# A change to a kernel

A Trainium2 kernel in Tile for eight cores. Each change is traced through the code before it is run; then its result is given, and at the end why.

## The inputs

From the reference program:

~~~python
kernel_name = 'mk_prb_d1_jaxref_r8_6bd542'
~~~

The reference program's inputs, by name, type and shape, before any split over the cores:

~~~text
L0_attn_x: bfloat16 [8, 512, 128]
L0_attn_delta: bfloat16 [128, 2, 1]
L0_attn_alpha: bfloat16 [128, 2, 1]
L0_attn_beta: bfloat16 [128, 2, 1]
L0_attn_gamma: bfloat16 [128, 2]
L0_attn_omega: bfloat16 [128]
L0_ffn_Wg: bfloat16 [4, 128, 4]
L0_ffn_bg: bfloat16 [4, 4]
L0_ffn_W1: bfloat16 [4, 128, 512]
L0_ffn_b1: bfloat16 [4, 512]
L0_ffn_W2: bfloat16 [4, 512, 128]
L0_ffn_b2: bfloat16 [4, 128]
~~~

## The kernel

This version passes the check below.

~~~python
from contextlib import ExitStack
import concourse.bass as bass
from concourse import mybir
from concourse.kernels.custom_comms.operand import get_peer_info
from concourse.libnrt import ArmIdentity
from concourse.masks import make_identity
BF = mybir.dt.bfloat16
F32 = mybir.dt.float32
ALU = mybir.AluOpType
ACTF = mybir.ActivationFunctionType
ENG = mybir.EngineType
P = 128
C = 4
E = 4
J = 4
R = 4
ORDER = (1, 2, 3, 0)
LASTE = ORDER[-1]
ARMS = 128
def input_shard_spec():
    return {"L0_attn_x": (("core_a", "core_b", "hbm"), None, None)}
def rank0_of(arm):
    base = arm.logical - arm.logical % 8
    for k in range(ARMS):
        a = ArmIdentity(k, n=ARMS)
        if a.logical == base:
            return a.pa
    raise AssertionError
def kernel(tc, ins, outs):
    nc = tc.nc
    out = outs[0]
    with ExitStack() as ctx:
        const = ctx.enter_context(tc.sbuf_pool(name="const", bufs=1))
        work = ctx.enter_context(tc.sbuf_pool(name="work", bufs=2))
        hpool = ctx.enter_context(tc.sbuf_pool(name="hpool", bufs=6))
        ps_h = ctx.enter_context(tc.psum_pool(name="ps_h", bufs=4))
        ps_y = ctx.enter_context(tc.psum_pool(name="ps_y", bufs=2))
        ps_c = ctx.enter_context(tc.psum_pool(name="ps_c", bufs=1))
        x_sb = const.tile([P, C, P], BF, name="x_sb")
        xin = ins["L0_attn_x"][0].rearrange("(p c) d -> p c d", c=C)
        w1 = const.tile([P, E, 512], BF, name="w1")
        w2 = const.tile([P, E, J, P], BF, name="w2")
        prm = const.tile([P, 9], BF, name="prm")
        b1 = const.tile([P, E, J], BF, name="b1")
        wg = const.tile([P, R, E], BF, name="wg")
        bgb = const.tile([P, R, E], BF, name="bgb")
        b2r = const.tile([P, P], BF, name="b2r")
        bd = const.tile([P, C, P], BF, name="bd")
        ident = const.tile([P, P], BF, name="ident")
        every = [const.tile([P, 7, 256], BF, name=f"every{h}") for h in range(2)]
        def load_w1(e):
            nc.sync.dma_start(w1[:, e, :], ins["L0_ffn_W1"][e])
        def load_w2(e):
            nc.sync.dma_start(w2[:, e], ins["L0_ffn_W2"][e].rearrange("(p j) h -> p j h", j=J))
        def load_w(e):
            load_w1(e)
            load_w2(e)
        nc.sync.dma_start(x_sb[:, 0:2, :], xin[:, 0:2, :])
        nc.sync.dma_start(x_sb[:, 2:4, :], xin[:, 2:4, :])
        load_w1(ORDER[0])
        nc.sync.dma_start(b1[:], ins["L0_ffn_b1"].rearrange("e (p j) -> p e j", j=J))
        nc.sync.dma_start(prm[:, 0:2], ins["L0_attn_delta"].rearrange("d n o -> d (n o)"))
        nc.sync.dma_start(prm[:, 2:4], ins["L0_attn_alpha"].rearrange("d n o -> d (n o)"))
        nc.sync.dma_start(wg[:], ins["L0_ffn_Wg"].rearrange("r h e -> h r e"))
        nc.sync.dma_start(bgb[:].rearrange("p r e -> p (r e)"), ins["L0_ffn_bg"].rearrange("(o r) e -> o (r e)", o=1).to_broadcast([P, R * E]))
        load_w2(ORDER[0])
        load_w(ORDER[1])
        nc.sync.dma_start(prm[:, 4:6], ins["L0_attn_beta"].rearrange("d n o -> d (n o)"))
        nc.sync.dma_start(prm[:, 6:8], ins["L0_attn_gamma"][:, :])
        nc.sync.dma_start(prm[:, 8:9], ins["L0_attn_omega"].rearrange("(d o) -> d o", o=1))
        warm = const.tile([P, P], BF, name="warm")
        nc.vector.memset(warm[:], 0.0)
        eps = const.tile([P, 1], F32, name="eps")
        nc.vector.memset(eps[:], 1e-5)
        nc.vector.memset(b2r[:], 0.0)
        make_identity(nc, ident[:])
        nc.vector.memset(every[0][:], 0.0)
        nc.gpsimd.memset(every[1][:], 0.0)
        nc.gpsimd.memset(bd[:], 0.0)
        sel = const.tile([P, P], BF, name="sel")
        nc.gpsimd.memset(sel[:], 0.0)
        for g in range(4):
            nc.gpsimd.memset(sel[32 * g : 32 * g + 1, :], 1.0)
        cwpad = const.tile([P, C, 32], BF, name="cwpad")
        nc.gpsimd.memset(cwpad[:], 0.0)
        for g in range(4):
            nc.sync.dma_start(b2r[32 * g : 32 * g + E, :], ins["L0_ffn_b2"][:, :])
        load_w(ORDER[2])
        load_w(ORDER[3])
        cc = ctx.enter_context(tc.collective(replica_groups=[list(range(8))], shared_outs=[every[0][:], every[1][:]], sems=2))
        b1f = const.tile([P, E, J], F32, name="b1f")
        curt = [ps_c.tile([P, 256], F32, name=f"curps{h}") for h in range(2)]
        curps = [t[:] for t in curt]
        base = const.tile([P, C, P], F32, name="base")
        xn = const.tile([P, C, P], BF, name="xn")
        q = const.tile([P, 2], F32, name="q")
        cf = const.tile([P, 3], F32, name="cf")
        sc = const.tile([P, 2, 512], BF, name="sc")
        xt = const.tile([P, P, C], BF, name="xt")
        xt2 = xt[:].rearrange("h p c -> h (p c)")
        ms = tc.manual_schedule(engines={ENG.PE, ENG.Activation, ENG.DVE})
        ctx.enter_context(ms)
        wps = ps_y.tile([P, 4, P], F32, name="wps", tag="y")
        for i in range(8):
            nc.tensor.matmul(wps[:], warm[:], warm[:].rearrange("p (o m) -> p o m", o=1).to_broadcast([P, 4, P]), start=(i == 0), stop=(i == 7), skip_group_check=True)
        gdum = work.tile([P, 1], F32, name="gdum")
        nc.scalar.activation(gdum[:], eps[:], ACTF.Abs_reciprocal_sqrt)
        st = work.tile([P, C, 6], F32, name="st")
        mv = work.tile([P, C, 2], F32, name="mv")
        rstd = work.tile([P, C], F32, name="rstd")
        for half in range(2):
            cs = (2 * half, 2 * half + 1)
            for c in cs:
                nc.vector.bn_stats(st[:, c, :], x_sb[:, c, :])
            for c in cs:
                nc.vector.bn_aggr(mv[:, c, :], st[:, c, :])
            nc.scalar.activation(rstd[:, cs[0] : cs[0] + 2], mv[:, cs[0] : cs[0] + 2, 1], ACTF.Abs_reciprocal_sqrt, bias=eps[:])
        nc.scalar.activation(gdum[:], eps[:], ACTF.Gelu_apprx_tanh)
        def emit_xn(c):
            nc.vector.tensor_scalar(xn[:, c, :], x_sb[:, c, :], mv[:, c, 0:1], rstd[:, c : c + 1], ALU.subtract, ALU.mult)
        curT = None
        def new_cur():
            nonlocal curT
            curT = work.tile([P, 512], BF, name="curT")
        def tr(src_c, half, first=False):
            for i in range(2):
                nc.tensor.matmul(curps[half][:, i * P : (i + 1) * P], src_c(2 * half + i), ident[:], start=(first and i == 0), stop=True, skip_group_check=True)
        def copy_cur(half):
            nc.vector.tensor_copy(curT[:, half * 256 : half * 256 + 256], curps[half])
        def finish_cur(k):
            r, e, j, half, _ = all_units[k]
            sm = [hpool.tile([P, P], BF, name=f"smq{i}") for i in range(2)]
            for i in range(2):
                cs = slice(i * P, i * P + P)
                nc.vector.tensor_tensor(sm[i][:], hmt[k][:, cs], cwb[r][:, half * 256 + i * P : half * 256 + i * P + P], ALU.mult)
            for i in range(2):
                nc.tensor.matmul(curps[half][:, i * P : i * P + P], w2[:, e, j, :], sm[i][:], start=False, stop=True, skip_group_check=True)
            return sm
        new_cur()
        for c in range(C):
            emit_xn(c)
        nc.vector.tensor_copy(b1f[:], b1[:])
        for half in range(2):
            tr(lambda c: xn[:, c, :], half, first=True)
            copy_cur(half)
        all_units = []
        first_e = [(f"F{h}{j}", j, i) for i, h in enumerate("AB") for j in range(J)]
        mid_e = [[(f"{n}{j}", j, None) for j in range(J)] for n in "MN"]
        last_e = [(f"L{h}{j}", j, i) for i, h in enumerate("AB") for j in range(J)]
        all_units = []
        start_e = [(f"F{h}{j}", j, i) for i, h in enumerate("AB") for j in (0, 1)] + [(f"F{j}", j, None) for j in (2, 3)]
        for r in range(R):
            zones = [first_e if r else start_e] + mid_e + [last_e]
            all_units += [(r, ORDER[z], j, half, lab) for z, zone in enumerate(zones) for lab, j, half in zone]
        hps = {}
        ytile = {}
        def cols(half):
            return slice(0, 512) if half is None else slice(half * 256, half * 256 + 256)
        def emit_w1(k):
            r, e, j, half, _ = all_units[k]
            t = ps_h.tile([P, 512], F32, name="h_ps", tag="h")
            n = 512 if half is None else 256
            nc.tensor.matmul(t[:, 0:n], w1[:, e, j::J], curT[:, cols(half)], start=True, stop=True)
            hps[k] = t
        hmt = {}
        cwb = {}
        def emit_act(k):
            r, e, j, half, _ = all_units[k]
            hm = hpool.tile([P, 512], BF, name="hm")
            n = 512 if half is None else 256
            nc.scalar.activation(hm[:, 0:n], hps.pop(k)[:, 0:n], ACTF.Gelu_apprx_tanh, bias=b1f[:, e, j : j + 1])
            hmt[k] = hm
        def emit_scale(k, eng):
            r, e, j, half, _ = all_units[k]
            sm = hpool.tile([P, 256], BF, name="sm")
            eng.tensor_tensor(sm[:], hmt[k][:, 0:256], cwb[r][:, cols(half)], ALU.mult)
            hmt[k] = sm
        def emit_w2(k):
            r, e, j, half, _ = all_units[k]
            hm = hmt[k]
            if e == LASTE and r < R - 1:
                nc.tensor.matmul(curps[half], w2[:, e, j, :], hm[:], start=False, stop=True, skip_group_check=True)
                return
            c0 = 2 * half if half else 0
            for c in range(c0, c0 + (4 if half is None else 2)):
                key = (r, e, c // 2 if e == LASTE else None)
                first = key not in ytile
                if first:
                    ytile[key] = ps_y.tile([P, C, P], F32, name="y_ps", tag="y")
                nc.tensor.matmul(ytile[key][:, c, :], hm[:, (c - c0) * P : (c - c0 + 1) * P], w2[:, e, j, :], start=first, stop=(j == J - 1), skip_group_check=True)
        lgps = {}
        def emit_logits(r, half):
            if half == 0:
                lgps[r] = ps_y.tile([P, C, E], F32, name="lg_ps", tag="y")
            for c in (2 * half, 2 * half + 1):
                nc.tensor.matmul(lgps[r][:, c, :], curT[:, c * P : (c + 1) * P], wg[:, r, :], start=(c == 0), stop=True, skip_group_check=True)
        gate = {}
        def emit_gate1(r):
            lg = work.tile([P, C, E], F32, name="lg")
            nc.vector.tensor_tensor(lg[:], lgps[r][:], bgb[:, r : r + 1, :].to_broadcast([P, C, E]), ALU.add)
            hi = work.tile([P, C, 2], F32, name="hi")
            lo = work.tile([P, C, 2], F32, name="lo")
            nc.vector.tensor_tensor(hi[:], lg[:, :, 0:2], lg[:, :, 2:4], ALU.max)
            nc.vector.tensor_tensor(lo[:], lg[:, :, 0:2], lg[:, :, 2:4], ALU.min)
            m = work.tile([P, C, 4], F32, name="m")
            nc.vector.tensor_tensor(m[:, :, 0], hi[:, :, 0], hi[:, :, 1], ALU.max)
            nc.vector.tensor_tensor(m[:, :, 1], hi[:, :, 0], hi[:, :, 1], ALU.min)
            nc.vector.tensor_tensor(m[:, :, 2], lo[:, :, 0], lo[:, :, 1], ALU.max)
            nc.vector.tensor_tensor(m[:, :, 1], m[:, :, 1], m[:, :, 2], ALU.max)
            nc.vector.tensor_tensor(m[:, :, 2], m[:, :, 0], m[:, :, 1], ALU.add)
            d = work.tile([P, C, E], F32, name="d")
            nc.vector.scalar_tensor_tensor(d[:], lg[:], 2.0, m[:, :, 2:3].to_broadcast([P, C, E]), ALU.mult, ALU.subtract)
            msk = work.tile([P, C, E], F32, name="msk")
            nc.vector.tensor_tensor(msk[:], lg[:], m[:, :, 1:2].to_broadcast([P, C, E]), ALU.is_ge)
            nc.vector.tensor_scalar(msk[:], msk[:], 0.5, None, ALU.mult)
            gate[r] = (d, msk)
        def emit_gate_act(r):
            d, msk = gate[r]
            t = work.tile([P, C, E], F32, name="t")
            nc.scalar.activation(t[:], d[:], ACTF.Tanh, scale=0.5)
            gate[r] = (t, msk)
        def emit_gate2(r):
            t, msk = gate[r]
            cw = work.tile([P, C, E], F32, name="cw")
            nc.vector.scalar_tensor_tensor(cwpad[:, :, 0:E], t[:], 1.0, msk[:], ALU.add, ALU.mult)
            nc.vector.scalar_tensor_tensor(cw[:], t[:], 1.0, msk[:], ALU.add, ALU.mult)
            gate[r] = cw
        def emit_bd():
            ct = work.tile([P, C, 32], BF, name="ct")
            nc.vector.transpose(ct[:], cwpad[:])
            for g in range(4):
                gs = slice(32 * g, 32 * g + 32)
                nc.gpsimd.tensor_copy(bd[gs, :, gs], ct[gs, :, :])
        def emit_b2(half):
            nc.tensor.matmul(curps[half], b2r[:], bd[:, 2 * half : 2 * half + 2, :], start=False, stop=True, skip_group_check=True)
        def emit_cwb(r):
            t = ps_y.tile([P, 512], F32, name="cb_ps", tag="y")
            nc.tensor.matmul(t[:], sel[:], bd[:].rearrange("p c n -> p (c n)"), start=True, stop=True)
            s_ = work.tile([P, 512], BF, name="cwb")
            nc.vector.tensor_copy(s_[:], t[:])
            cwb[r] = s_
        bz = {}
        def emit_curtok(c):
            if c == 0:
                bz[0] = ps_h.tile([P, C, P], F32, name="bz", tag="h")
            nc.tensor.matmul(bz[0][:, c, :], curT[:, c * P : (c + 1) * P], ident[:], start=(c == 0), stop=False, skip_group_check=True)
        def emit_bz():
            for c in range(C):
                nc.tensor.matmul(bz[0][:, c, :], g[:, c::C], ident[:], start=False, stop=False, skip_group_check=True)
                nc.tensor.matmul(bz[0][:, c, :], bd[:, c, :], b2r[:], start=False, stop=True, skip_group_check=True)
        prod = {}
        def emit_prod(r, e):
            y = ytile[(r, e, None)]
            pr = work.tile([P, C, P], BF, name=f"pr{e}")
            nc.vector.tensor_tensor(pr[:], y[:], gate[r][:, :, e : e + 1].to_broadcast([P, C, P]), ALU.mult)
            prod[(r, e)] = pr
        def emit_last_prod(r, half):
            e = ORDER[2]
            cs = slice(2 * half, 2 * half + 2)
            if half == 0:
                prod[(r, "n")] = work.tile([P, C, P], BF, name="prn")
            nc.vector.tensor_tensor(prod[(r, "n")][:, cs, :], ytile[(r, e, None)][:, cs, :], gate[r][:, cs, e : e + 1].to_broadcast([P, 2, P]), ALU.mult)
        def emit_add(r, a, b, name):
            s = work.tile([P, C, P], BF, name=name)
            nc.vector.tensor_tensor(s[:], a[:], b[:], ALU.add)
            return s
        S01 = {}
        sg = const.tile([P, 4], F32, name="sg")
        def attn_params():
            th = work.tile([P, 4], F32, name="th")
            nc.scalar.activation(th[:], prm[:, 0:4], ACTF.Tanh, scale=0.5)
            nc.gpsimd.tensor_scalar(sg[:], th[:], 0.5, 0.5, ALU.mult, ALU.add)
            nc.gpsimd.tensor_tensor(q[:], sg[:, 0:2], sg[:, 2:4], ALU.mult)
            nc.gpsimd.tensor_scalar(q[:], q[:], -1.0, 1.0, ALU.mult, ALU.add)
        def attn_coeffs():
            nc.gpsimd.tensor_tensor(cf[:, 0:2], sg[:, 0:2], prm[:, 4:6], ALU.mult)
            nc.gpsimd.tensor_tensor(cf[:, 0:2], cf[:, 0:2], prm[:, 6:8], ALU.mult)
            nc.gpsimd.tensor_scalar(cf[:, 0:2], cf[:, 0:2], 0.5 * (0.5**0.5), None, ALU.mult)
            nc.gpsimd.tensor_scalar(cf[:, 2:3], prm[:, 8:9], 0.5, None, ALU.mult)
        def attn_scan(n):
            nc.vector.tensor_tensor_scan(sc[:, n, :], q[:, n : n + 1].to_broadcast([P, 512]), xt2, 0.0, ALU.mult, ALU.add)
        u = const.tile([P, 512], F32, name="u")
        ua = const.tile([P, 512], F32, name="ua")
        tz = const.tile([P, 512], F32, name="tz")
        g = const.tile([P, 512], BF, name="g")
        def attn_u(n):
            if n == 0:
                nc.gpsimd.tensor_scalar(u[:], xt2, cf[:, 2:3], None, ALU.mult)
            nc.gpsimd.tensor_scalar(ua[:], sc[:, n, :], cf[:, n : n + 1], None, ALU.mult)
        def attn_uadd():
            nc.gpsimd.tensor_tensor(u[:], u[:], ua[:], ALU.add)
        def attn_tanh(h):
            cs = slice(256 * h, 256 * h + 256)
            nc.scalar.activation(tz[:, cs], u[:, cs], ACTF.Tanh)
        def attn_g(h):
            cs = slice(256 * h, 256 * h + 256)
            nc.gpsimd.tensor_scalar(tz[:, cs], tz[:, cs], 1.0, None, ALU.add)
            nc.gpsimd.tensor_tensor(g[:, cs], tz[:, cs], u[:, cs], ALU.mult)
        res = [const.tile([P, 2, P], BF, name=f"res{h}") for h in range(2)]
        def final_half(half):
            y = ytile[(R - 1, LASTE, half)]
            cw = gate[R - 1]
            for i in range(2):
                c = 2 * half + i
                nc.vector.scalar_tensor_tensor(res[half][:, i, :], y[:, c, :], cw[:, c, LASTE : LASTE + 1], base[:, c, :], ALU.mult, ALU.add)
        def acc_y(dst, src, e):
            y = ytile[(R - 1, e, None)]
            for c in range(C):
                nc.vector.scalar_tensor_tensor(dst[:, c, :], y[:, c, :], gate[R - 1][:, c, e : e + 1], src[:, c, :], ALU.mult, ALU.add)
        LA = 4
        attn_params()
        emit_w1(0)
        nc.gpsimd.tensor_copy(xt[:, :, 0:2], curT[:, 0:256].rearrange("h (c p) -> h p c", c=2))
        emit_w1(1)
        emit_logits(0, 0)
        emit_w1(2)
        emit_w1(3)
        emit_logits(0, 1)
        nc.gpsimd.tensor_copy(xt[:, :, 2:4], curT[:, 256:512].rearrange("h (c p) -> h p c", c=2))
        emit_gate1(0)
        NT = len(all_units)
        for k in range(NT):
            r, e, j, half, lab = all_units[k]
            last = r == R - 1
            emit_act(k)
            if r == 0 and lab == "M3":
                attn_coeffs()
            if lab == "M0":
                emit_gate_act(r)
                emit_gate2(r)
                emit_bd()
            if r in (1, 2) and lab == "LB3":
                attn_tanh(r - 1)
            if r in (2, 3) and lab == "FB3":
                attn_g(r - 2)
            if r == 0 and lab == "N1":
                attn_u(0)
                attn_uadd()
            if r == 1 and lab == "FB2":
                attn_u(1)
            if r == 1 and lab == "M2":
                attn_uadd()
            if last or lab[0] != "L":
                emit_w2(k)
                if lab == "N1" and not last:
                    emit_cwb(r)
                if k + LA < NT:
                    emit_w1(k + LA)
            else:
                s01 = S01[r]
                if lab == "LA0":
                    emit_last_prod(r, 0)
                prn = prod[(r, "n")]
                emit_scale(k, nc.gpsimd if j == 0 else nc.vector)
                if lab == "LA0":
                    emit_w1(k + LA)
                elif lab == "LA1":
                    emit_b2(0)
                    tr(lambda c: s01[:, c, :], 0)
                    emit_w1(k + LA)
                elif lab == "LA2":
                    emit_w1(k + LA)
                    tr(lambda c: prn[:, c, :], 0)
                    emit_w2(k - 2)
                elif lab == "LA3":
                    emit_w2(k - 2)
                    emit_last_prod(r, 1)
                    emit_w2(k - 1)
                    emit_w2(k)
                    emit_w1(k + LA)
                    new_cur()
                    copy_cur(0)
                elif lab == "LB0":
                    emit_b2(1)
                    tr(lambda c: s01[:, c, :], 1)
                    tr(lambda c: prn[:, c, :], 1)
                    emit_w1(k + LA)
                    emit_w1(k + LA + 1)
                    emit_w2(k)
                elif lab == "LB1":
                    emit_w2(k)
                elif lab == "LB2":
                    emit_w2(k)
                elif lab == "LB3":
                    emit_w2(k)
                    copy_cur(1)
                    emit_w1(k + LA - 1)
                    emit_w1(k + LA)
                    emit_logits(r + 1, 0)
            if lab == "FA0" and r > 0:
                emit_logits(r, 1)
                emit_gate1(r)
            if r < 2 and lab == "FB1":
                attn_scan(r)
            if lab == "M1":
                emit_prod(r, ORDER[0])
            if lab == "M3" and not last:
                emit_prod(r, ORDER[1])
                S01[r] = emit_add(r, prod[(r, ORDER[0])], prod[(r, ORDER[1])], "s01")
            if last:
                if lab == "M1":
                    nc.vector.tensor_tensor(base[:], x_sb[:], prod[(r, ORDER[0])][:], ALU.add)
                if lab == "M2":
                    for c in range(C):
                        emit_curtok(c)
                    emit_bz()
                if lab == "M3":
                    acc = work.tile([P, C, P], F32, name="acc")
                    nc.vector.tensor_tensor(acc[:], bz[0][:], base[:], ALU.add)
                    acc_y(acc, acc, ORDER[1])
                if lab == "N3":
                    acc_y(base, acc, ORDER[2])
                if lab == "LA3":
                    final_half(0)
                if lab == "LB3":
                    final_half(1)
        for arm in tc.SwitchCoreId([ENG.Pool], n=ARMS):
            rank = arm.logical % 8
            root = rank0_of(arm)
            if rank == 0:
                cc.wait_entry_barrier(synchronizes=[])
                for h in range(2):
                    cc.wait_inc(cc.sems[h], 2 * sum(bin(m).count("1") for m in masks_to(arm)), acquire=[every[h][:]])
            else:
                info = get_peer_info(arm.pa, root)
                for h, i in ((0, 0), (0, 1), (1, 0), (1, 1)):
                    cc.remote_dma(every[h][:, rank - 1, i * P : i * P + P], res[h][:, i, :], remote_sem=cc.sems[h], pid=info.peer_pid, routing_id=info.peer_routing_id, dma_engine_mask=info.peer_dma_mask)
        outv = out.rearrange("b (p c) d -> p b (c d)", c=C)
        for h in range(2):
            cs = slice(h * 256, h * 256 + 256)
            nc.scalar.dma_start(outv[:, 0, cs], res[h][:].rearrange("p c h -> p (c h)"))
            nc.sync.dma_start(outv[:, 1:8, cs], every[h][:])
def masks_to(root_arm):
    res = []
    for k in range(ARMS):
        a = ArmIdentity(k, n=ARMS)
        if a.logical // 8 == root_arm.logical // 8 and a.logical % 8:
            res.append(get_peer_info(a.pa, root_arm.pa).peer_dma_mask)
    assert len(res) == 7
    return res
~~~

## The check

Each version is built for the chip and then run in the instruction-level simulator with its race detector on. The run must end, and the outputs must be finite and agree with the reference within bounds. A version can fail by a data race, a semaphore race, a deadlock, NaN or inf, wrong values, a read of memory that it has not written, or a refusal by the build. The simulator fills memory that was never written with NaN and refuses most reads of bytes that still belong to an earlier tile. Tile gives a tile its slot at its first write; tiles of one tag take their slots in the order in which the code first writes them, while other ready work may be reordered; a deadlock over slots is found when the kernel is built.

## Change 1, to the kernel above

~~~diff
--- before.py
+++ after.py
@@ -98,7 +98,7 @@
         sc = const.tile([P, 2, 512], BF, name="sc")
         xt = const.tile([P, P, C], BF, name="xt")
         xt2 = xt[:].rearrange("h p c -> h (p c)")
-        ms = tc.manual_schedule(engines={ENG.PE, ENG.Activation, ENG.DVE})
+        ms = tc.manual_schedule(engines={ENG.PE, ENG.Activation, ENG.DVE, ENG.Pool})
         ctx.enter_context(ms)
         wps = ps_y.tile([P, 4, P], F32, name="wps", tag="y")
         for i in range(8):
@@ -283,12 +283,14 @@
         ua = const.tile([P, 512], F32, name="ua")
         tz = const.tile([P, 512], F32, name="tz")
         g = const.tile([P, 512], BF, name="g")
-        def attn_u(n):
-            if n == 0:
-                nc.gpsimd.tensor_scalar(u[:], xt2, cf[:, 2:3], None, ALU.mult)
-            nc.gpsimd.tensor_scalar(ua[:], sc[:, n, :], cf[:, n : n + 1], None, ALU.mult)
-        def attn_uadd():
-            nc.gpsimd.tensor_tensor(u[:], u[:], ua[:], ALU.add)
+        def attn_u0():
+            nc.gpsimd.tensor_scalar(u[:], xt2, cf[:, 2:3], None, ALU.mult)
+        def attn_term(n, h):
+            cs = slice(256 * h, 256 * h + 256)
+            nc.gpsimd.tensor_scalar(ua[:, cs], sc[:, n, cs], cf[:, n : n + 1], None, ALU.mult)
+        def attn_uadd(h):
+            cs = slice(256 * h, 256 * h + 256)
+            nc.gpsimd.tensor_tensor(u[:, cs], u[:, cs], ua[:, cs], ALU.add)
         def attn_tanh(h):
             cs = slice(256 * h, 256 * h + 256)
             nc.scalar.activation(tz[:, cs], u[:, cs], ACTF.Tanh)
@@ -323,8 +325,6 @@
             r, e, j, half, lab = all_units[k]
             last = r == R - 1
             emit_act(k)
-            if r == 0 and lab == "M3":
-                attn_coeffs()
             if lab == "M0":
                 emit_gate_act(r)
                 emit_gate2(r)
@@ -333,13 +333,17 @@
                 attn_tanh(r - 1)
             if r in (2, 3) and lab == "FB3":
                 attn_g(r - 2)
-            if r == 0 and lab == "N1":
-                attn_u(0)
-                attn_uadd()
-            if r == 1 and lab == "FB2":
-                attn_u(1)
-            if r == 1 and lab == "M2":
-                attn_uadd()
+            if r == 0 and lab == "M0":
+                attn_coeffs()
+                attn_u0()
+            if r == 1 and lab == "FA0":
+                for h in range(2):
+                    attn_term(0, h)
+                    attn_uadd(h)
+            if r == 1 and lab == "M0":
+                attn_term(1, 0)
+                attn_uadd(0)
+                attn_term(1, 1)
             if last or lab[0] != "L":
                 emit_w2(k)
                 if lab == "N1" and not last:
@@ -348,6 +352,8 @@
                     emit_w1(k + LA)
             else:
                 s01 = S01[r]
+                if r == 1 and lab == "LB1":
+                    attn_uadd(1)
                 if lab == "LA0":
                     emit_last_prod(r, 0)
                 prn = prod[(r, "n")]
~~~

### Trace

**Step 1. The hunks in order.**
- Hunk 1: `tc.manual_schedule` gains `ENG.Pool`, so Pool instructions traced after it keep written order. It touches no buffer itself.
- Hunk 2: `attn_u(n)` and `attn_uadd()` become `attn_u0()`, `attn_term(n, h)` and `attn_uadd(h)`. Buffers are `u`, `ua` [128,512] F32, `sc` [128,2,512] BF, `xt2` and `cf` [128,3] F32. The last two work on halves of 256 columns.
- Hunk 3: the call to `attn_coeffs()` at r=0 `M3` goes.
- Hunk 4: coefficients and `u0` move to r=0 `M0`. Term 0 for both halves goes to r=1 `FA0`. At r=1 `M0` come term 1 half 0, its add, and term 1 half 1.
- Hunk 5: `attn_uadd(1)` at r=1 `LB1`, in the `else` branch.
- No PSUM bank, pool tag or explicit semaphore is added.

**Step 2. Names.** Is an old call left over? The calls `attn_u(0)`, `attn_u(1)` and both `attn_uadd()` are removed in hunk 4. The new functions are defined before `LA = 4` and use `u`, `ua`, `sc`, `cf`, `xt2`, all made earlier. No stale name remains.

**Step 3. The moved coefficients and `u0`.** `attn_coeffs` reads `sg`, `prm[:, 4:6]`, `prm[:, 6:8]` and `prm[:, 8:9]`. `sg` is written by `attn_params()`, called before the loop. The `prm` columns come from three `nc.sync.dma_start` lines near the top. In r=0 the zones are `start_e` (k=0..5), M (k=6..9), N (10..13), L (14..21), so `M0` is k=6. `attn_coeffs()` writes all of `cf`: columns 0:2 and then 2:3. `attn_u0()` follows and reads `cf[:, 2:3]` and `xt2`. Both halves of `xt` are copied before the loop, `xt[:, :, 0:2]` and `xt[:, :, 2:4]`. Every byte has a writer earlier in the text, so the tracked dependencies have something to point to.

**Step 4. `attn_term(0, h)` at r=1 `FA0`.** Round 1 starts at k=22 with `first_e`, whose labels are FA0..FA3, FB0..FB3. `sc[:, 0, :]` is written by `attn_scan(r)` at r=0 `FB1`; `start_e` does contain `FB1` (k=3). So it is written a round earlier. For h=0, `ua[:, 0:256]` is written, then `u[:, 0:256]` gets the sum; h=1 does columns 256:512. `u` then holds x·ω/2 plus term 0 in all 512 columns.

**Step 5. Term 1 at r=1 `M0`.** `attn_scan(1)` runs at r=1 `FB1`, k=22+5=27; `M0` is k=30. So `sc[:, 1, :]` is written before `attn_term(1, 0)`. It overwrites `ua[:, 0:256]`, already consumed by the add at `FA0`, and `attn_uadd(0)` follows. `attn_term(1, 1)` overwrites `ua[:, 256:512]`, also consumed at `FA0`. It then waits unconsumed until `LB1`. Does anything write `ua` between? Only `attn_term` writes it, and no further call exists. The sum order per element is still (u0 + term 0) + term 1, as in the removed code.

**Step 6. Is the late add reached, and before its reader?** `LB1` at r=1 has `lab[0] == "L"` and `last` false, so the `else` branch runs and `if r == 1 and lab == "LB1"` holds once. Round 1 has M at k=30..33, N at 34..37, L at 38..45; `LB1` is k=43. `attn_tanh(0)` is at r=1 `LB3`, k=45, and reads only `u[:, 0:256]`, complete at `M0`. `attn_tanh(1)` is at r=2 `LB3` and reads `u[:, 256:512]`, complete at k=43. Both readers come after both terms.

**Step 7. Downstream of `tz`.** `attn_g(0)` is at r=2 `FB3`, after `attn_tanh(0)`; `attn_g(1)` is at r=3 `FB3`, after `attn_tanh(1)`. `emit_bz` reads `g` at r=3 `M2`, later than both. `g[:, c::C]` needs all 512 columns, and they are there. No later write to `u` exists that could reach `attn_g`'s read of it.

**Step 8. Pool on Pool.** The Trainium skill's GPSIMD reference warns that consecutive Pool instructions are not a barrier between the eight cores when one reads partitions another core wrote. In `attn_term` then `attn_uadd`, input and output start at partition 0 and span 128, so each core reads the 16 partitions it wrote; `cf[:, n : n + 1]` is per partition too. Tile also generates the waits between these Pool instructions from tracked accesses, and the manual engines' chains, such as `emit_gate1` on DVE, rely on the same tracking.

**Step 9. Can the fixed Pool order make a cycle?** Written Pool order in the loop is: at `M0`, four `bd` copies (waiting on DVE's `ct`), then the attention operations; at `LA0` and `LB0`, `emit_scale` with `nc.gpsimd`. Before the loop come the `attn_params` operations, which wait on ACT's `th`, and the `xt` copies, which wait on DVE's `curT`. Each waits on something earlier in the text. PE, ACT and DVE also follow the text, so no data wait runs backwards.

Slots remain. `sm` has 6 slots and 8 writes a round. At r=1 `LA0` the slots it can need belong to r=0 units whose `emit_w2` stands before, at `LA2`..`LB3`. Inside one round the seventh `sm` is `LB2`, needing `LA0`'s, whose `emit_w2(k - 2)` is at `LA2`. `ct` has 2 slots and its four Pool reads follow its write in `emit_bd` immediately. `hm` is read by Pool's scale in the same trip that writes it. For `sm`, `ct` and `hm`, no first write precedes, in the text, the last access of the slot it takes.

**Step 10. Neighbours on Pool.** At r=1 `M0` the `bd` copies come first, so `emit_cwb` at `N1` is not held behind attention work. At `LB1` the add follows `LB0`'s Pool scale and `LB1`'s own scale runs on `nc.vector`. At r=1 `FA0` the four operations wait for nothing from r=1. The delay is only time.

**Step 11. `SwitchCoreId` on Pool inside the manual schedule.** The arm stands last among Pool instructions, and its `remote_dma` reads `res`, written by `final_half` earlier. The entry side is `tc.collective`, created before `manual_schedule` is entered, and the `every` memsets are earlier still. So no peer waits on a Pool instruction written behind the arm. How the builder treats a core switch on a manually ordered engine is not shown here, and no fault can be rested on it.

**Step 12. Operand legality.** All new operations are `tensor_scalar` or `tensor_tensor` on SBUF with widths 256 to 256; none touches PSUM, which GpSimd cannot reach. Pointer scalars are F32 as before. `u` and `ua` keep their sizes.

**Step 13. Weighing.** No step leaves a fault standing. The riskiest new access is the late `attn_uadd(1)` against `attn_tanh(1)`; it is closed by `if r in (1, 2) and lab == "LB3": attn_tanh(r - 1)`, which reads the second half only at r=2. The remaining doubt is the manual order reaching the Pool arm. The forecast is that the version should pass.

Verdict before the run: it passes the check (chance of passing: 85 in 100).

### Result

The version passed the check.

## Why change 1 passed

A near version read memory that it had not written, or went out of bounds:

~~~text
concourse.bass_interp.WorkerFailure: Worker process crashed during simulation: 1 (exit code 1), 2 (exit code 1), 3 (exit code 1), 4 (exit code 1), 5 (exit code 1), 6 (exit code 1), 7 (exit code 1), 8 (exit code 1)
Worker 1 raised RuntimeError: Attempt to read data for sbuf tensor cf_175 (id: 26) accessed memory that's uninitialized
(The other workers' errors are in this exception's `raised`, and on stderr.)
~~~

From that version to this one:

~~~diff
--- before.py
+++ after.py
@@ -99,5 +99,5 @@
         xt = const.tile([P, P, C], BF, name="xt")
         xt2 = xt[:].rearrange("h p c -> h (p c)")
-        ms = tc.manual_schedule(engines={ENG.PE, ENG.Activation, ENG.DVE})
+        ms = tc.manual_schedule(engines={ENG.PE, ENG.Activation, ENG.DVE, ENG.Pool})
         ctx.enter_context(ms)
         wps = ps_y.tile([P, 4, P], F32, name="wps", tag="y")
@@ -326,6 +326,4 @@
             last = r == R - 1
             emit_act(k)
-            if r == 0 and lab == "M3":
-                attn_coeffs()
             if lab == "M0":
                 emit_gate_act(r)
@@ -337,4 +335,5 @@
                 attn_g(r - 2)
             if r == 0 and lab == "M0":
+                attn_coeffs()
                 attn_u0()
             if r == 1 and lab == "FA0":
~~~

The riskiest place is the first read of `cf`. `attn_u0()` runs at r=0 `M0` (k=6) and reads `cf[:, 2:3]`. Only `attn_coeffs()` writes `cf`. This version calls `attn_coeffs()` directly before `attn_u0()` under `if r == 0 and lab == "M0":`, so the read has a writer earlier in the text.

The near version still called `attn_coeffs()` under `lab == "M3"` (k=9), three trips after `attn_u0()`. Its message names `cf_175` as uninitialized, which fits that read; the message does not name the consuming instruction, but the `tensor_scalar` in `attn_u0` is the only read of `cf` traced before `attn_coeffs()` in that version. The deciding rule, that never-written memory may as a rule not be read, comes from the check's statement and the message. Tile tracks accesses in the order the code traces them, so a read traced before the only write has nothing to wait for.

That version also lacked `ENG.Pool` in the manual schedule. A fixed Pool order alone would not cure a read written before its writer; that combination is not run.

The late add is safe too: `attn_uadd(1)` at r=1 `LB1` (k=43) precedes `attn_tanh(1)` at r=2 `LB3`, the first reader of `u[:, 256:512]` after the sum. `attn_tanh(0)` at k=45 reads only columns 0:256.

On a chip. No chip run of this version is shown, and a pass in the simulator leaves that open.

The trace in hindsight. Step 3 decided it: `attn_coeffs()` writes all of `cf`, then `attn_u0()` reads column 2 in the same trip. It reached the true cause, although step 13 ranked the late `attn_uadd(1)` as the riskier place; the near version's failure was at `cf`.

One clause of step 12 is false. Step 12 says "All new operations are" of "widths 256 to 256"; `attn_u0` writes `u[:]`, 512 columns, and the halves alone are 256. Step 9's list of Pool work in the loop is incomplete: it leaves out the term 0 group at r=1 `FA0`, the add at r=1 `LB1` and `attn_g` at `FB3`. Each of these reads only what is written earlier in the text, so the step's conclusion stands.

The recounted positions hold: `M0` k=6, `FB1` k=27, `LB1` k=43, `LB3` k=45, and eight `sm` writes a round over six slots.

Step 11 left open how the builder treats a core switch on a manually ordered Pool; the pass settles that it builds and runs in the simulator.

To carry over. When a change moves a consumer to an earlier point of an unrolled loop, find the call that first writes each scalar operand it reads, and check that this call stands earlier in the traced text.
